# A change to a kernel

A Trainium2 kernel in Tile. Each change is traced through the code before it is run; then its result is given, and at the end why.

## The inputs

The reference program's inputs, by name, type and shape:

~~~text
x: float32 [128, 64, 256]
adj: float32 [64, 64]
L0_gnn_Wg0: float32 [256, 256]
L0_gnn_bg0: float32 [256]
L0_gnn_Wg1: float32 [256, 256]
L0_gnn_bg1: float32 [256]
L0_gnn_Wih: float32 [4, 1024, 256]
L0_gnn_Whh: float32 [4, 1024, 256]
L0_gnn_bih: float32 [4, 1024]
L0_gnn_bhh: float32 [4, 1024]
L1_gnn_W1: float32 [512, 256]
L1_gnn_b1: float32 [512]
L1_gnn_g1: float32 [512]
L1_gnn_be1: float32 [512]
L1_gnn_W2: float32 [256, 512]
L1_gnn_b2: float32 [256]
L1_gnn_g2: float32 [256]
L1_gnn_be2: float32 [256]
L2_gnn_W_lin: float32 [256, 256]
L2_gnn_W_val: float32 [256, 256]
L2_gnn_a: float32 [4, 64]
L2_gnn_W_out: float32 [256, 256]
L2_gnn_src: int32 [512]
L2_gnn_dst: int32 [512]
L3_gnn_W1: float32 [256, 128]
L3_gnn_b1: float32 [128]
L3_gnn_W2: float32 [128, 256]
L3_gnn_b2: float32 [256]
~~~

## The kernel

This version passes the check below. Parts that the changes do not touch are left out, as marked.

~~~python
from contextlib import ExitStack
import concourse.bass as bass
import concourse.tile as tile
from concourse import mybir
from concourse._compat import with_exitstack
F32 = mybir.dt.float32
I32 = mybir.dt.int32
AF = mybir.ActivationFunctionType
ALU = mybir.AluOpType
AX = mybir.AxisListType
PSUM = bass.MemoryType.PSUM
N = 64
NB = 128
D = 256
P = 128
E = 512
NT = NB * N // P
# ... lines 18 to 20 left out
LEAF = 16
# ... lines 22 to 24 left out
SWEEPS = 30
# ... lines 26 to 54 left out
def const_array():
    import numpy as np
    blocks = _const_blocks()
    at, pos = 0, {}
# ... lines 59 to 62 left out
CONST_POS = const_array()[1]
CONST_COLS = sum(w for _, w in CONST_POS.values())
def u(ap):
    return ap.bitcast(I32)
class Eigh:
    def __init__(self, tc, keep, tmp, psum, consts, ident, ones):
        self.tc, self.nc = tc, tc.nc
        self.keep, self.tmp, self.psum = keep, tmp, psum
        self.ident, self.ones = ident[:N, :N], ones[:N, :N]
        self.consts = consts
        self.junk = keep.tile([N, N], F32, tag="junk", name="junk")
    def c(self, name):
        at, w = CONST_POS[name]
        return self.consts[:, at : at + w]
    def t(self, tag, w=1, bufs=None):
        return self.tmp.tile([N, w], F32, tag=tag, name=tag, bufs=bufs)
    def ps(self, w=N, rows=N):
        return self.psum.tile([P, 512], F32, tag="eps", name="eps")[:rows, :w]
# ... lines 81 to 99 left out
    def copy(self, o, a):
        self.nc.vector.tensor_copy(o, a)
# ... lines 102 to 119 left out
    def rows_of(self, o, col, n):
        dg, ps = self.t("dg", N), self.ps(n)
# ... lines 122 to 128 left out
        ps = self.ps()
        self.nc.tensor.transpose(ps, x, self.ident)
        self.copy(o, ps)
    def leaves(self, dcol, e, d16, e16, Z, flip):
# ... lines 133 to 135 left out
        self.nc.vector.tensor_reduce(m1, drow, AX.X, ALU.max, apply_absolute_value=True)
# ... lines 137 to 156 left out
        dr, er = self.t("dr", LEAF), self.t("er", LEAF)
# ... lines 158 to 168 left out
        L = LEAF
# ... lines 170 to 180 left out
    def ql_step(self, d, e, Z, flip, neg):
        L = LEAF
        iota = self.c("iota")[:, :L]
        T = self.t
# ... lines 185 to 236 left out
        for i in range(L - 2, -1, -1):
# ... lines 238 to 241 left out
            M, rM, f4 = T("M"), T("rM"), T("f4")
# ... lines 243 to 273 left out
        np_, ql = T("np"), T("ql", L)
# ... lines 275 to 278 left out
        a, c, x1, x2, sm, df, rt, r1, r2 = (
# ... lines 280 to 303 left out
        cc, ct, same, one = (T(k) for k in ("vcc", "vct", "vsame", "vone"))
# ... lines 305 to 367 left out
    def merge(self, n, Qbd, dcol, erow, Qout, lam):
        T, nc = self.t, self.nc
        diag, same = self.c(f"diag{n}"), self.c(f"same{n}")
# ... lines 371 to 383 left out
        drow, rank, cmp, eq = T("drow", N)[:, :n], T("rank"), T("cmp", N)[:, :n], T("eq", N)[:, :n]
# ... lines 385 to 394 left out
        ps = self.ps(n)
# ... lines 396 to 398 left out
        QT = T("mQT", N)
        self.transposed(QT, Qbd)
        ps = self.ps(n)
# ... lines 402 to 408 left out
        ps = self.ps(n)
# ... lines 410 to 412 left out
        self.nc.vector.tensor_reduce(m1, ds, AX.X, ALU.max, apply_absolute_value=True)
# ... lines 414 to 422 left out
        keep = T("keep", N, bufs=1)[:, :n]
# ... lines 424 to 499 left out
        mid, den, sm, ng = T("mid"), T("den", N)[:, :n], T("smr"), T("ng")
# ... lines 501 to 520 left out
        for _ in range(80):
# ... lines 522 to 533 left out
        num, dn = T("num", N)[:, :n], T("dnm", N)[:, :n]
# ... lines 535 to 569 left out
        S = T("S", N)[:, :n]
        self.block_transpose(S, V, n)
        bd, bt = T("bd", N), T("bt", N)
        self.blocks(bd, qo[:, 0, :], n, grp)
        self.transposed(bt, bd)
        ps = self.ps(n)
# ... lines 576 to 589 left out
    def from_leaves(self, d16, e16, Z, flip, e, QT, U, UT):
        k = self.keep
        self.leaf_ql(d16, e16, Z, flip)
        bd = k.tile([N, N], F32, tag="gqbd", name="gqbd")
        Q32 = k.tile([N, 32], F32, tag="gq32", name="gq32")
        Q64 = k.tile([N, 2, N], F32, tag="gq64", name="gq64")
        dcol, lam, lam2 = (k.tile([N, 1], F32, tag=t, name=t) for t in ("gdcol", "glam", "glam2"))
        self.blocks(bd, Z, LEAF, self.c("leaf"))
        self.dot(dcol, d16, self.c("d16"))
        self.merge(32, bd, dcol, e, Q32, lam)
        self.blocks(bd, Q32, 32, self.c("grp32"))
        self.merge(64, bd, lam, e, Q64[:, 0, :], lam2)
        self.products(QT, Q64, U, UT)
# ... lines 603 to 609 stand in the diff
        for _ in range(3):
            if w == 1:
                self.stt(a, y, h, y, ALU.mult, ALU.mult)
            else:
                self.mul(a, y, h)
# ... lines 615 to 620 stand in the diff
        self.stt(o, h, 2.0, y, ALU.mult, ALU.mult)
    def tridiagonal(self, A0, QT, e, dcol):
        gt, idn = self.c("gt"), self.ident
        H = self.keep.tile([N, N], F32, tag="Hh", name="Hh")
        self.copy(H, idn)
        AR, W = self.t("AR", 2 * N), self.t("W", 2 * N)
        ps = self.ps(N)
        self.mm(ps, A0[:, 0:1].to_broadcast([N, N]), idn)
        self.copy(AR[:, :N], A0)
        self.copy(AR[:, N:], ps)
        self.copy(W[:, N:], idn)
        for i in range(N - 2):
            A, R = AR[:, :N], AR[:, N:]
# ... lines 634 to 646 left out
            yield
# ... lines 648 to 650 left out
            bm, k, uc = self.t("bm"), self.t("kk"), self.t("uc")
# ... lines 652 to 656 left out
            self.copy(H[:, i : i + 1], idn[:, i : i + 1])
            self.mul(uc, uc, k)
            self.stt(H[:, i + 1 :], R[:, i + 1 :], uc, idn[:, i + 1 :], ALU.mult, ALU.add)
            yield
# ... lines 661 to 688 stand in the diff
        for t in (DE, CS, GA, P_, RP, Xn, En):
            v.memset(t, 0.0)
# ... lines 691 to 693 left out
        def first(s):
# ... lines 695 to 698 left out
            self.tt(NG[:, s, : L - 1], E2[:, : L - 1], ab[:, : L - 1], ALU.is_ge)
            self.stt(act[:, : L - 1], NG[:, s, : L - 1], 100.0, iox, ALU.mult, ALU.add)
            v.tensor_reduce(LA[:, s : s + 1], act[:, : L - 1], AX.X, ALU.min)
        for s in range(SWEEPS):
# ... lines 703 to 708 left out
            pr, r3 = T("qpr", 3 * L).rearrange("p (k j) -> p k j", k=3), T("qr3", 3)
# ... lines 710 to 723 left out
            G, C = GA[:, s, :], CS[:, 0, s, :]
# ... lines 725 to 729 left out
            for i in range(L - 2, lo - 1, -1):
# ... lines 731 to 739 left out
                if i % 2 == 0:
                    yield
            S = CS[:, 1, s, :]
            j, j1 = slice(lo, L - 1), slice(lo + 1, L - 1)
            self.mul(S[:, j], RP[:, j], C[:, j])
            self.mul(S[:, j], S[:, j], E2[:, j])
            self.tt(Xn[:, lo + 1 :], D[:, lo : L - 1], G[:, lo : L - 1], ALU.add)
            self.put(Xn[:, lo:], oh[:, lo:], sh.to_broadcast([N, L - lo]))
            self.tt(Xn[:, lo:], Xn[:, lo:], G[:, lo:], ALU.subtract)
# ... lines 749 to 751 left out
            self.tt(P_[:, j1], P_[:, j1], En[:, j1], ALU.add)
            self.mul(En[:, j], S[:, j], P_[:, j])
# ... lines 754 to 760 stand in the diff
        v.tensor_reduce(bad, f[:, :, : L - 1], AX.XY, ALU.max)
# ... lines 762 to 770 stand in the diff
        self.stt(Q[:, :, : L - 1], GA[:, :, : L - 1], 4.0, GA[:, :, 1:], ALU.mult, ALU.mult)
        self.put(one[:, :, : L - 1], GE[:, :, : L - 1], Q[:, :, : L - 1])
        for s in range(SWEEPS):
            self.mul(SG[:, s + 1, : L - 1], SG[:, s, : L - 1], one[:, s, : L - 1])
            if s % 8 == 7:
                yield
        for k in range(2):
            v.memset(f, 1.0 - k)
            self.put(f, GE, CS[:, k])
            self.rsqrt(Q, f)
            self.mul(CS[:, k], f, Q)
            yield
        S = CS[:, 1, :, : L - 1]
        self.stt(S, S, -4.0, SG[:, :SWEEPS, : L - 1], ALU.mult, ALU.mult)
# ... lines 785 to 814 left out
    def last_pair(self, D, el, flip, l2):
        T, L = self.t, LEAF
        dl, dn = D[:, L - 2 : L - 1], D[:, L - 1 : L]
        a, c, x1, x2, sm, df, rt, r1, r2 = (
# ... lines 819 to 841 left out
        cc, ct, same, one = (T(k) for k in ("vcc", "vct", "vsame", "vone"))
# ... lines 843 to 873 left out
    def merge_fast(self, n, Qbd, dcol, erow, Qout, lam, bad):
        T, v = self.t, self.nc.vector
        diag, same, grp = self.c(f"diag{n}"), self.c(f"same{n}"), self.c(f"grp{n}")
        W = lambda tag, bufs=None: T(tag, N, bufs=bufs)[:, :n]
# ... lines 878 to 888 left out
        dg, sel, sb = W("dg"), T("sel", N), T("selb", N)
# ... lines 890 to 892 left out
        ps = self.ps(2 * N).rearrange("p (k i) -> p k i", k=2)[:, :, :n]
# ... lines 894 to 899 left out
        dr, zr = dz[:, 0, :], dz[:, 1, :]
        tol, mx, small, keep, zk, z2 = T("tol"), T("mm1"), W("small"), W("keep", 1), W("zk", 1), W("zsq")
        v.tensor_reduce(mx, dz, AX.XY, ALU.max, apply_absolute_value=True)
# ... lines 903 to 942 left out
        mid, lo, hw, org, sm, ng, right = (T(k, bufs=1) for k in ("mid", "lo", "hw", "org", "smr", "ng", "right"))
# ... lines 944 to 962 left out
        for it in range(80):
# ... lines 964 to 973 left out
        DT, num, dn = W("DT"), W("num"), W("dnm")
# ... lines 975 to 993 left out
        ps = self.ps(n)
# ... lines 995 to 1006 left out
        S, bd, bt = W("S"), T("bd", N), T("bt", N)
# ... lines 1008 to 1011 left out
        ps = self.ps(n)
        self.mm(ps, bt, S)
        self.copy(Qout, ps)
    def steps(self, A, U, UT):
        k = self.keep
        kt = lambda tag, shape: k.tile([N] + shape, F32, tag=tag, name=tag)
        QT, e, dcol = kt("QT", [2, N]), kt("e", [N]), kt("dcol", [1])
        d16, e16, Z0, flip = kt("d16", [LEAF]), kt("e16", [LEAF]), kt("Z0", [LEAF]), kt("flip", [1])
        bad = kt("bad", [1])
        self.state = d16, e16, Z0, flip, e, QT
        self.bad = bad
        self.nc.vector.memset(e, 0.0)
        yield from self.tridiagonal(A, QT[:, 0, :], e, dcol)
        self.leaves(dcol, e, d16, e16, Z0, flip)
        yield
# ... lines 1027 to 1032 stand in the diff
            self.ts(bd[:, g * LEAF : (g + 1) * LEAF], Z, self.c("half")[:, g : g + 1], ALU.mult)
        self.dot(dcol, self.keep_d, self.c("d16"))
        yield
        yield from self.merge_fast(32, bd, dcol, e, Q32, lam, bad)
        self.blocks(bd, Q32, 32, self.c("grp32"))
        yield
        yield from self.merge_fast(64, bd, lam, e, Q64[:, 0, :], lam2, bad)
        self.products(QT, Q64, U, UT)
def inv_sqrt(nc, pool, o, h):
    s = pool.tile(list(h.shape), F32, tag="is_s", name="is_s")
    r = pool.tile(list(h.shape), F32, tag="is_r", name="is_r")
    nc.scalar.activation(s, h, AF.Sqrt)
    nc.vector.reciprocal(r, s)
    nc.vector.tensor_tensor(r, r, h, ALU.mult)
    nc.vector.tensor_tensor(r, r, s, ALU.add)
    nc.vector.reciprocal(r, r)
    nc.vector.tensor_scalar(o, r, 2.0, None, ALU.mult)
class Norm:
    def __init__(self, nc, pool, X, n):
        self.nc, self.pool, self.X, self.n = nc, pool, X, n
# ... lines 1053 to 1064 left out
    def flush(self):
# ... lines 1066 to 1069 left out
        inv_sqrt(nc, self.pool, rs[:, :n], v[:, :n])
        for k, t in enumerate(self.todo):
            x = self.X[:, t, :]
# ... lines 1073 to 1075 left out
def tile_adj_resnorm(ctx: ExitStack, tc: tile.TileContext, I: dict, out: bass.AP, layers: int = 4):
    nc = tc.nc
    v, s, te = nc.vector, nc.scalar, nc.tensor
    const = ctx.enter_context(tc.tile_pool(name="const", bufs=1))
    def load(name, shape, src, eng=nc.sync, dtype=F32):
        t = const.tile(shape, dtype, tag=name, name=name)
# ... lines 1082 to 1100 stand in the diff
    WE = sum(w for _, w in EDGE)
    dram = ctx.enter_context(tc.tile_pool(name="dram", bufs=1, space=bass.MemoryType.DRAM))
    edge_d = dram.tile([P, WE], F32, tag="edge_d", name="edge_d")
    def edge_tables(t):
        at, o = 0, {}
        for name, w in EDGE:
# ... lines 1107 to 1113 stand in the diff
        GG, lg, kp, br, ES, ED = edge_tables(edge_s)
        pmod = gt_("pmod", [P, 1])
# ... lines 1116 to 1122 stand in the diff
        ec, ecf = gt_("ec", [P, 2, 4], I32), gt_("ecf", [P, 2, 4])
# ... lines 1124 to 1130 stand in the diff
        nc.gpsimd.iota(ic, pattern=[[P, 4]], base=0, channel_multiplier=1)
        v.tensor_copy(icf, ic)
        kr, kc, cmp, rank = gt_("kr", [P, E]), gt_("kc", [P, 4]), gt_("cmp_", [P, E]), gt_("rank_", [P, 4])
        v.scalar_tensor_tensor(kr, ef[:, 0, :], float(E), itf, ALU.mult, ALU.add)
        v.scalar_tensor_tensor(kc, ecf[:, 0, :], float(E), icf, ALU.mult, ALU.add)
        PM = gt_("PM", [P, 4, E])
        for k in range(4):
            v.tensor_scalar(cmp, kr, kc[:, k : k + 1], None, ALU.is_lt)
            v.tensor_reduce(rank[:, k : k + 1], cmp, AX.X, ALU.add)
# ... lines 1140 to 1153 stand in the diff
                          start=(k == 0), stop=(k == 3))
        v.tensor_copy(sc_.rearrange("p k w -> p (k w)"), ps[:, :8])
        for k in range(4):
            for w, o in enumerate((ES, ED)):
                v.tensor_scalar(o[:, k, :], iot, sc_[:, k, w : w + 1], None, ALU.is_equal)
# ... lines 1159 to 1245 stand in the diff
        s.dma_start(bh, I["bhh"])
        v.tensor_tensor(bl, bl, bh, ALU.add)
        b0c = lw.tile([P, 2], F32, tag="b0c", name="b0c")
        s.dma_start(b0c, I["bg0"].rearrange("o (c p) -> p (o c)", p=P))
        b2c = lw.tile([P, D], F32, tag="b2c", name="b2c")
        s.dma_start(b2c, I["bg1"].partition_broadcast(P).rearrange("p o d -> p (o d)"))
        negc = lw.tile([P, 2, N], F32, tag="negc", name="negc")
        b0w = lw.tile([P, 2, P], F32, tag="b0w", name="b0w")
        rs = lw.tile([P, 1], F32, tag="rs", name="rs")
        ps = pp.tile([P, 512], F32, tag="ps", name="ps")
        te.matmul(ps[:, :P], ones, bda, start=True, stop=True)
        for c in range(2):
            v.tensor_scalar(negc[:, c, :], ps[:, :N], b0c[:, c : c + 1], -1.0, ALU.mult, ALU.mult)
            v.tensor_scalar(b0w[:, c, :], ones, b0c[:, c : c + 1], None, ALU.mult)
        ps = pp.tile([P, 512], F32, tag="ps", name="ps")
        te.matmul(ps[:, :1], bda, ones[:, 0:1], start=True, stop=True)
        v.tensor_copy(rs, ps[:, :1])
        ps = pp.tile([P, 512], F32, tag="ps", name="ps")
# ... lines 1264 to 1312 stand in the diff
                M = (b1 - b0) * nw * TG
                at = lambda c, k: hn[:, c, b0:b1, k : k + (nw - 1) * p + 1 : p, :]
                cst_ = l0.tile([P, 2, 512], F32, tag="lc", name="lc", bufs=2)
                hst = None
                for k in range(p):
                    gates = {}
# ... lines 1319 to 1337 stand in the diff
                        v.tensor_tensor(cs2, gi, gg, ALU.mult)
                    else:
                        v.tensor_tensor(gi, gi, gg, ALU.mult)
                        v.tensor_tensor(cs2, cs2, gates[1][:, :, :M], ALU.mult)
                        v.tensor_tensor(cs2, cs2, gi, ALU.add)
                    s.activation(gg, cs2, AF.Tanh)
                    if k < p - 1:
                        hst = l0.tile([P, 2, 512], F32, tag="lh", name="lh", bufs=2)
                        v.tensor_tensor(hst[:, :, :M], go, gg, ALU.mult)
                    else:
                        wb = lambda a, c: a[:, c, :].rearrange("p (b w j) -> p b w j", w=nw, j=TG)
                        for c in range(2):
                            v.tensor_tensor(at(c, k), wb(go, c), wb(gg, c), ALU.mult)
# ... lines 1351 to 1371 stand in the diff
            eng.dma_start(t, src)
            return t
        w1 = lload("w1", [P, 2, 512], kio(I["W1T"]))
        w2 = lload("w2", [P, 4, D], kio(I["W2T"]))
        vec1 = lload("vec1", [P, 3, 4], I["vec1"], s)
        vec2 = lload("vec2", [P, 3, 2], I["vec2"], s)
        NQ = NT // 4
        Y = lw.tile([P, NQ, 2, 512], F32, tag="Y", name="Y")
        st1 = lw.tile([P, 4, NQ, 6], F32, tag="st1", name="st1")
        st2 = lw.tile([P, 2, NQ, 6], F32, tag="st2", name="st2")
        xd = [dram.tile([P, 4, D], F32, tag=f"xd{q}", name=f"xd{q}") for q in range(NQ)]
        def affine(tag, st, vec, n):
            mv = sm.tile([P, n, 2], F32, tag=tag + "mv", name=tag + "mv")
# ... lines 1385 to 1401 left out
        for q in range(NQ):
            nc.sync.dma_start(xd[q], xq(q))
            at = sm.tile([P, 2, 512], F32, tag="at", name="at")
            for k in range(2):
                ps = pp.tile([P, 512], F32, tag="ps", name="ps")
                for j in range(4):
                    te.matmul(ps[:, j * P : (j + 1) * P], X[:, q * 4 + j, k * P : (k + 1) * P], bdah,
                              start=True, stop=True)
                s.copy(at[:, k, :], ps)
            for c in range(4):
                ps = pp.tile([P, 512], F32, tag="ps", name="ps")
                for k in range(2):
# ... lines 1414 to 1419 stand in the diff
            for c in (2, 3, 0, 1):
                s.activation(h[:, c, :], first(q, c), AF.Relu, bias=sh1[:, c : c + 1], scale=sc1[:, c : c + 1])
            nc.sync.dma_start(xq(q), xd[q])
            for c in range(2):
                ps = pp.tile([P, 512], F32, tag="ps", name="ps")
                for k in range(4):
# ... lines 1426 to 1435 stand in the diff
            for j in range(4):
                ps = pp.tile([P, 512], F32, tag="ps", name="ps")[:, :D]
                for c in range(2):
                    te.transpose(ps[:, c * P : (c + 1) * P], y[:, c, j * P : (j + 1) * P], ident)
                ln.add(q * 4 + j, ps)
    if layers == 2:
        return finish()
# ... lines 1443 to 1449 stand in the diff
        GG, lg, kp, br, ES, ED = edge_tables(edge_s)
        heads = lw.tile([P, P], F32, tag="heads", name="heads")
        s.dma_start(heads, I["heads"])
        acol = lw.tile([P, 2], F32, tag="acol", name="acol")
        s.dma_start(acol, I["acol"])
        wq = lw.tile([P, 2, D + 4], F32, tag="wq", name="wq")
        wv = lw.tile([P, 2, D], F32, tag="wv", name="wv")
        nc.sync.dma_start(wq[:, :, :D], kio(I["WqvT"])[:, :, :D])
        nc.sync.dma_start(wv, kio(I["WqvT"])[:, :, D:])
        wo = lw.tile([P, 2, D], F32, tag="wo", name="wo")
        nc.sync.dma_start(wo, kio(I["WoT"]))
        ah = lw.tile([P, 2, 2], F32, tag="ah", name="ah")
# ... lines 1462 to 1465 left out
        ps = pp.tile([P, 512], F32, tag="m", name="m")
# ... lines 1467 to 1471 left out
        ps = pp.tile([P, 512], F32, tag="m", name="m")
# ... lines 1473 to 1489 left out
        def scores(half):
            xv = []
            sc = [pc.tile([P, 512], F32, tag="sc", name="sc") for _ in range(2)]
            for tt in range(HT):
                t = half * HT + tt
                ps = pp.tile([P, 512], F32, tag="m", name="m")
                for c in range(2):
                    te.transpose(ps[:, c * P : (c + 1) * P], X[:, t, c * P : (c + 1) * P], ident)
                xT = sm.tile([P, 2, P], F32, tag="xT", name="xT")
                v.tensor_copy(xT.rearrange("p c n -> p (c n)"), ps[:, :D])
                pq = pp.tile([P, 512], F32, tag="m", name="m")[:, : D + 4]
                pv = pp.tile([P, 512], F32, tag="m", name="m")[:, :D]
                for c in range(2):
                    te.matmul(pq, xT[:, c, :], wq[:, c, :], start=(c == 0), stop=(c == 1))
# ... lines 1504 to 1510 stand in the diff
                    v.tensor_copy(QB[half][r, :, :, 2 * tt + b], xq[r, D:].rearrange("p (c h) -> p c h", c=2))
                for c in range(2):
                    pl = [pg.tile([P, 512], F32, tag="l", name="l") for _ in range(2)]
                    for b in range(2):
                        r = slice(b * N, (b + 1) * N)
                        te.matmul(pl[b], xq[r, c * P : (c + 1) * P], GG[r, :], start=True, stop=True)
                    for b in range(2):
                        hb = 2 * tt + b
                        xs = sm.tile([P, E], F32, tag="xs", name="xs", bufs=4)
                        if b == 0 or tt % 4:
                            s.activation(xs, pl[b], AF.Relu)
# ... lines 1522 to 1535 stand in the diff
                v.tensor_tensor(e, e, f, ALU.subtract)
                s.activation(e, e, AF.Exp)
                v.tensor_tensor_scan(f, kf, e, 0.0, ALU.mult, ALU.add)
# ... lines 1539 to 1542 left out
                for k in range(4):
                    te.transpose(ps[:, k * P : (k + 1) * P], e[:, k * P : (k + 1) * P], ident)
                s.copy(at[:, :, c], ps.rearrange("p (k h b) -> p k h b", k=4, h=2))
            return at
        def weights(at):
            av = at.rearrange("p k c h (t b) -> p k (c h) t b", b=2)
            for s0 in range(0, N, 4):
                ps = pg.tile([P, 512], F32, tag="l", name="l")
                for i in range(4):
                    so = sm.tile([P, 4, N], F32, tag="so", name="so", bufs=4)
                    nc.gpsimd.tensor_tensor(so, ED, ES[:, :, s0 + i : s0 + i + 1].to_broadcast([P, 4, N]), ALU.mult)
                    for k in range(4):
                        for b in range(2):
                            te.matmul(ps[b * N : (b + 1) * N, i * P : (i + 1) * P], so[:, k, :], av[:, k, :, :, b],
                                      start=(k == 0), stop=(k == 3))
                v.tensor_copy(M2[:, :, :, s0 : s0 + 4], ps.rearrange("p (i h t) -> p h t i", i=4, h=4))
        def values(half, xv):
            for t0 in range(0, HT, 2):
                yT = sm.tile([P, 2, 2, P], F32, tag="yT", name="yT")
                for b in range(2):
                    r = slice(b * N, (b + 1) * N)
                    py = pp.tile([P, 512], F32, tag="m", name="m")
                    for i in range(2):
                        for h in range(4):
                            o = i * P + (h // 2) * N
                            te.matmul(py[(h % 2) * N : (h % 2 + 1) * N, o : o + N],
                                      xv[t0 + i][r, h * N : (h + 1) * N], M2[r, h, t0 + i, :], start=True, stop=True)
                    (s.copy if b else v.tensor_copy)(yT[:, :, :, r], py[:, :D].rearrange("p (i c n) -> p i c n", i=2, c=2))
                for i in range(2):
                    po = pp.tile([P, 512], F32, tag="m", name="m")[:, :D]
                    for c in range(2):
                        te.matmul(po, yT[:, i, c, :], wo[:, c, :], start=(c == 0), stop=(c == 1))
                    ln.add(half * HT + t0 + i, po)
        for half in range(2):
            sc, xv = scores(half)
            weights(softmax(sc))
# ... lines 1579 to 1586 stand in the diff
        w2 = lw.tile([P, D], F32, tag="w32", name="w32")
        nc.sync.dma_start(w2, I["W32"])
        b1 = lw.tile([P, 1], F32, tag="b31", name="b31")
        s.dma_start(b1, I["b31"])
        b2 = lw.tile([1, D], F32, tag="b32", name="b32")
        s.dma_start(b2, I["b32"])
        ln = Norm(nc, sm, X, 4)
        ov = out.rearrange("(t b) n d -> (b n) t d", b=2)
        for q in range(NT // 4):
            ag = sm.tile([P, 2, 512], F32, tag="ag", name="ag")
            for k in range(2):
                ps = pp.tile([P, 512], F32, tag="ps", name="ps")
                for j in range(4):
                    te.matmul(ps[:, j * P : (j + 1) * P], X[:, q * 4 + j, k * P : (k + 1) * P], bdu,
                              start=True, stop=True)
                v.tensor_copy(ag[:, k, :], ps)
            ps = pp.tile([P, 512], F32, tag="ps", name="ps")
# ... lines 1604 to 1608 left out
                ps = pp.tile([P, 512], F32, tag="ps", name="ps")[:, :D]
# ... lines 1610 to 1613 left out
                ps = pp.tile([P, 512], F32, tag="ps", name="ps")[:, :D]
# ... lines 1615 to 1617 left out
def host_arrays(i):
# ... lines 1619 to 1623 left out
    pp = np.arange(P)
# ... lines 1625 to 1671 left out
~~~

## The check

Each version is built for the chip and then run in the instruction-level simulator with its race detector on. The run must end, and the outputs must be finite and agree with the reference within bounds. A version can fail by a data race, a semaphore race, a deadlock, NaN or inf, wrong values, a read of memory that it has not written, or a refusal by the build. The simulator fills memory that was never written with NaN and refuses most reads of bytes that still belong to an earlier tile. Tile gives a tile its slot at its first write; tiles of one tag take their slots in the order in which the code first writes them, while other ready work may be reordered; a deadlock over slots is found when the kernel is built.

## Change 1, to the kernel above

~~~diff
--- before.py
+++ after.py
@@ -603,7 +603,7 @@
 class FastEigh(Eigh):
     def rsqrt(self, y, h):
         w = y.free_size()
-        a = self.t("rq_a", w)
+        a = self.t("rq_a", w) if w <= 64 else self.qt("qone", [w])
         if len(h.shape) > 2:
             a = a.rearrange("p (a b) -> p a b", b=h.shape[2])
         self.ts(u(y), u(h), -0.5, ALU.mult, float(0x5F3759DF), ALU.add)
@@ -615,6 +615,8 @@
                 self.mul(a, a, y)
             self.ts(a, a, -0.5, ALU.mult, 1.5, ALU.add)
             self.mul(y, y, a)
+    def qt(self, tag, shape):
+        return self.ql.tile([N] + shape, F32, tag=tag, name=tag)
     def twice_sqrt(self, o, h):
         y = self.t("ts_y", h.free_size())
         self.rsqrt(y, h)
@@ -661,28 +663,29 @@
             ps = self.ps(2 * N)
             self.mm(ps[:, :N], A, H)
             self.mm(ps[:, N:], H, W[:, N:])
+            yield
             W = self.t("W", 2 * N)
             self.copy(W, ps)
-            yield
             ps = self.ps(2 * N)
             self.mm(ps[:, :N], H, W[:, :N])
             self.mm(ps[:, N:], W[:, i + 1 : i + 2].to_broadcast([N, N]), H)
+            yield
             AR = self.t("AR", 2 * N)
             self.copy(AR, ps)
-            yield
         self.dot(dcol, AR[:, :N], idn)
         self.copy(e[:, N - 2 : N - 1], AR[:, 2 * N - 1 : 2 * N])
         self.copy(QT, W[:, N:])
     def leaf_ql_fast(self, d16, e16, flip, Z, bad):
         L, T, v = LEAF, self.t, self.nc.vector
         keep = lambda tag, shape: self.keep.tile([N] + shape, F32, tag=tag, name=tag)
+        big = self.qt
         DE = keep("DE", [3, L])
         D, DF, E2 = (DE[:, k, :] for k in range(3))
         self.keep_d = D
-        CS = keep("CS", [2, SWEEPS, L])
-        GA = keep("GA", [SWEEPS, L])
-        GE = keep("GE", [SWEEPS, L])
-        NG = keep("NG", [SWEEPS + 1, L])
+        CS = big("CS", [2, SWEEPS, L])
+        GA = big("GA", [SWEEPS, L])
+        GE = big("GE", [SWEEPS, L])
+        NG = big("NG", [SWEEPS + 1, L])
         LA = keep("LA", [SWEEPS + 1])
         P_, RP, Xn, En = (keep(k, [L]) for k in ("qP", "qRP", "qX", "qE"))
         io, iox = self.c("iota")[:, :L], self.c("iotax")
@@ -754,7 +757,7 @@
             self.put(E2[:, j], ge[:, j], En[:, j])
             yield
         first(SWEEPS)
-        f = T("qf", SWEEPS * L, bufs=1).rearrange("p (s j) -> p s j", j=L)
+        f = big("qf", [SWEEPS, L])
         b1, b2 = T("qb1"), T("qb2")
         self.tt(f[:, :, 0], LA[:, :SWEEPS], self.c("start"), ALU.is_lt)
         self.mul(f[:, :, 1 : L - 1], NG[:, :SWEEPS, 1 : L - 1], GE[:, :, 1 : L - 1])
@@ -762,9 +765,9 @@
         self.ts(b1, LA[:, SWEEPS : SWEEPS + 1], 99.0, ALU.is_lt)
         self.tt(bad, bad, b1, ALU.max)
         yield
-        SG = T("qSG", (SWEEPS + 1) * L, bufs=1).rearrange("p (s j) -> p s j", j=L)
-        Q = T("qQ", SWEEPS * L, bufs=1).rearrange("p (s j) -> p s j", j=L)
-        one = T("qone", SWEEPS * L, bufs=1).rearrange("p (s j) -> p s j", j=L)
+        SG = big("qSG", [SWEEPS + 1, L])
+        Q = big("qQ", [SWEEPS, L])
+        one = big("qone", [SWEEPS, L])
         self.half_sign(GA, GA)
         self.half_sign(SG[:, 0, :], e16)
         v.memset(one, 1.0)
@@ -1027,6 +1030,7 @@
         Z = kt("Z", [LEAF])
         self.copy(Z, Z0)
         yield from self.leaf_ql_fast(d16, e16, flip, Z, bad)
+        self.ql_done = True
         bd, Q32, Q64 = kt("qbd", [N]), kt("q32", [32]), kt("q64", [2, N])
         lam, lam2 = kt("lam", [1]), kt("lam2", [1])
         for g in range(2):
@@ -1082,19 +1086,15 @@
         eng.dma_start(t, src)
         return t
     ident = load("ident", [P, P], I["ident"])
-    cst = load("cst", [N, CONST_COLS], I["consts"])
     bda = const.tile([P, P], F32, tag="bda", name="bda")
     v.memset(bda, 0.0)
     for b in range(2):
         nc.sync.dma_start(bda[b * N : (b + 1) * N, b * N : (b + 1) * N], I["adjT"])
+    adj = load("adj", [N, N], I["adj"], s)
+    cst = load("cst", [N, CONST_COLS], I["consts"], nc.gpsimd)
     X = const.tile([P, NT, D], F32, tag="X", name="X")
     xt = I["x"].rearrange("(t b) n d -> (b n) t d", b=2)
-    for g in range(8):
-        (nc.sync if g % 2 else nc.gpsimd).dma_start(X[:, 8 * g : 8 * g + 8, :], xt[:, 8 * g : 8 * g + 8, :])
-    adj = load("adj", [N, N], I["adj"], s)
     kio = lambda w: w.rearrange("(k p) f -> p k f", p=P)
-    wg0 = load("wg0", [P, 2, D], kio(I["Wg0"]), s)
-    wg1 = load("wg1", [P, 2, D], kio(I["Wg1"]), s)
     ones = const.tile([P, P], F32, tag="ones", name="ones")
     v.memset(ones, 1.0)
     EDGE = (("GG", E), ("lg", E), ("kp", E + 1), ("br", E + 1), ("ES", 4 * N), ("ED", 4 * N))
@@ -1107,7 +1107,58 @@
             o[name] = t[:, at : at + w]
             at += w
         return [o[k] for k in ("GG", "lg", "kp", "br")] + [o[k].rearrange("p (k n) -> p k n", n=N) for k in ("ES", "ED")]
-    with tc.tile_pool(name="gk", bufs=1) as gk, tc.tile_pool(name="gp", bufs=2, space=PSUM) as gp:
+    bdah = const.tile([P, P], F32, tag="bdah", name="bdah")
+    bdu = const.tile([P, P], F32, tag="bdu", name="bdu")
+    bdut = const.tile([P, P], F32, tag="bdut", name="bdut")
+    ek = ctx.enter_context(tc.tile_pool(name="ek", bufs=1))
+    et = ctx.enter_context(tc.tile_pool(name="et", bufs=1))
+    eps = ctx.enter_context(tc.tile_pool(name="eps", bufs=1, space=PSUM))
+    def col(tag):
+        return ek.tile([P, 1], F32, tag=tag, name=tag)
+    def psum(rows, w):
+        return eps.tile([P, 512], F32, tag="eps", name="eps")[:rows, :w]
+    cs_, deg, dg, jk = col("cs_"), col("deg"), col("dg"), ek.tile([P, P], F32, tag="jk", name="jk")
+    v.tensor_reduce(cs_, bda, AX.X, ALU.add)
+    ps = psum(P, 1)
+    te.matmul(ps, bda, ones[:, 0:1], start=True, stop=True)
+    v.tensor_tensor(deg, ps, cs_, ALU.add)
+    v.tensor_tensor(jk, bda, ident, ALU.mult)
+    v.tensor_reduce(dg, jk, AX.X, ALU.add)
+    v.tensor_tensor(deg, deg, dg, ALU.subtract)
+    deg1, dinv, dv = col("deg1"), col("dinv"), ek.tile([P, P], F32, tag="dv_", name="dv_")
+    v.tensor_scalar(deg1, deg, 1.0, None, ALU.add)
+    inv_sqrt(nc, et, dinv, deg1)
+    v.tensor_scalar(dv, ident, dinv, None, ALU.mult)
+    ps = psum(P, P)
+    te.matmul(ps, ones, dv, start=True, stop=True)
+    v.tensor_tensor(jk, bda, ident, ALU.add)
+    v.scalar_tensor_tensor(bdah, jk, dinv, ps, ALU.mult, ALU.mult)
+    dpos, A = col("dpos"), ek.tile([N, N], F32, tag="A", name="A")
+    v.tensor_scalar(dpos, deg, 0.0, None, ALU.is_gt)
+    v.tensor_scalar(deg1, deg, 1e-30, None, ALU.max)
+    inv_sqrt(nc, et, dinv, deg1)
+    v.tensor_tensor(dinv, dinv, dpos, ALU.mult)
+    v.tensor_scalar(dv, ident, dinv, None, ALU.mult)
+    dr = psum(N, N)
+    te.matmul(dr, ones[:N, :N], dv[:N, :N], start=True, stop=True)
+    ps = psum(N, N)
+    te.transpose(ps, adj, ident[:N, :N])
+    v.tensor_tensor(A, adj, ps, ALU.add)
+    v.tensor_scalar(jk[:N, :N], ident[:N, :N], deg[:N], None, ALU.mult)
+    v.scalar_tensor_tensor(A, A, -0.5, jk[:N, :N], ALU.mult, ALU.add)
+    v.scalar_tensor_tensor(A, A, dinv[:N], dr, ALU.mult, ALU.mult)
+    U = ek.tile([P, N], F32, tag="U", name="U")
+    UT = ek.tile([P, N], F32, tag="UT", name="UT")
+    fast = FastEigh(tc, ek, et, eps, cst, ident, ones)
+    pieces = fast.steps(A, U, UT) if layers > 3 else iter(())
+    owed = [0.0]
+    fast.ql_done = layers < 4
+    def pump(n):
+        owed[0] += n
+        while owed[0] >= 1:
+            owed[0] -= 1
+            next(pieces, None)
+    def sort_edges(gk, gp):
         def gt_(tag, shape, dtype=F32, bufs=None):
             return gk.tile(shape, dtype, tag=tag, name=tag, bufs=bufs)
         edge_s = gt_("edge_s", [P, WE])
@@ -1116,7 +1167,7 @@
         s.dma_start(pmod, I["pmod"])
         iot = gt_("iot", [P, N])
         nc.gpsimd.dma_start(iot, I["iota"])
-        ei, ef = gt_("ei", [P, 2, E], I32), gt_("ef", [P, 2, E])
+        ei, ef = gt_("PM", [P, 2, E], I32), gt_("ef", [P, 2, E])
         for k, name in enumerate(("src", "dst")):
             nc.gpsimd.dma_start(ei[:, k, :], I[name].partition_broadcast(P))
         v.tensor_copy(ef, ei)
@@ -1124,7 +1175,7 @@
         for k, name in enumerate(("src", "dst")):
             nc.gpsimd.dma_start(ec[:, k, :], I[name].rearrange("(k p) -> p k", p=P))
         v.tensor_copy(ecf, ec)
-        it, itf = gt_("it", [P, E], I32), gt_("itf", [P, E])
+        it, itf = gt_("row0", [P, E], I32), gt_("itf", [P, E])
         nc.gpsimd.iota(it, pattern=[[1, E]], base=0, channel_multiplier=0)
         v.tensor_copy(itf, it)
         ic, icf = gt_("ic", [P, 4], I32), gt_("icf", [P, 4])
@@ -1140,14 +1191,14 @@
             v.tensor_scalar(PM[:, k, :], itf, rank[:, k : k + 1], None, ALU.is_equal)
         row = [gt_(f"row{w}", [P, E]) for w in range(2)]
         for w in range(2):
-            ps = gp.tile([P, 512], F32, tag="gp", name="gp")
+            ps = gp.tile([P, 512], F32, tag="ps", name="ps")
             for k in range(4):
                 lb = gt_("lb", [P, P], bufs=2)
                 v.tensor_scalar(lb, ones, ecf[:, w, k : k + 1], None, ALU.mult)
                 te.matmul(ps, lb, PM[:, k, :], start=(k == 0), stop=(k == 3))
             v.tensor_copy(row[w], ps)
         sc_ = gt_("sc_", [P, 4, 2])
-        ps = gp.tile([P, 512], F32, tag="gp", name="gp")
+        ps = gp.tile([P, 512], F32, tag="ps", name="ps")
         for j in range(4):
             for k in range(4):
                 te.matmul(ps[:, 2 * j : 2 * j + 2], PM[:, k, j * P : (j + 1) * P], ecf[:, :, k],
@@ -1159,87 +1210,44 @@
         v.memset(kp, 0.0)
         v.tensor_tensor(kp[:, 1:E], row[0][:, 1:], row[0][:, : E - 1], ALU.is_equal)
         v.tensor_scalar(br, kp, 1.0, 1e30, ALU.subtract, ALU.mult)
-        OS, OD = gt_("OS", [P, E]), gt_("OD", [P, E])
+        OS, OD = gt_("kr", [P, E]), gt_("OD", [P, E])
         v.tensor_scalar(OS, row[0], pmod, None, ALU.is_equal)
         v.tensor_scalar(OD, row[1], pmod, None, ALU.is_equal)
         v.tensor_tensor(GG, OS, OD, ALU.add)
-        ps = gp.tile([P, 512], F32, tag="gp", name="gp")
+        ps = gp.tile([P, 512], F32, tag="ps", name="ps")
         te.matmul(ps[:N, :], adj, OS[:N, :], start=True, stop=True)
-        pick = gt_("pick", [N, E])
+        pick = gt_("cmp_", [P, E])[:N]
         v.tensor_tensor(pick, ps[:N, :], OD[:N, :], ALU.mult)
-        ps = gp.tile([P, 512], F32, tag="gp", name="gp")
+        ps = gp.tile([P, 512], F32, tag="ps", name="ps")
         te.matmul(ps, ones[:N, :], pick, start=True, stop=True)
-        v.tensor_scalar(cmp, ps, 1e-8, None, ALU.add)
-        s.activation(lg, cmp, AF.Ln)
+        v.tensor_scalar(OD, ps, 1e-8, None, ALU.add)
+        s.activation(lg, OD, AF.Ln)
         nc.sync.dma_start(edge_d, edge_s)
-    bdah = const.tile([P, P], F32, tag="bdah", name="bdah")
-    bdu = const.tile([P, P], F32, tag="bdu", name="bdu")
-    bdut = const.tile([P, P], F32, tag="bdut", name="bdut")
-    with tc.tile_pool(name="ek", bufs=1) as ek, tc.tile_pool(name="et", bufs=2) as et, tc.tile_pool(
-        name="eps", bufs=6, space=PSUM
-    ) as eps:
-        def col(tag):
-            return ek.tile([P, 1], F32, tag=tag, name=tag)
-        def psum(rows, w):
-            return eps.tile([P, 512], F32, tag="eps", name="eps")[:rows, :w]
-        cs_, deg, dg, jk = col("cs_"), col("deg"), col("dg"), ek.tile([P, P], F32, tag="jk", name="jk")
-        v.tensor_reduce(cs_, bda, AX.X, ALU.add)
-        ps = psum(P, 1)
-        te.matmul(ps, bda, ones[:, 0:1], start=True, stop=True)
-        v.tensor_tensor(deg, ps, cs_, ALU.add)
-        v.tensor_tensor(jk, bda, ident, ALU.mult)
-        v.tensor_reduce(dg, jk, AX.X, ALU.add)
-        v.tensor_tensor(deg, deg, dg, ALU.subtract)
-        deg1, dinv, dv = col("deg1"), col("dinv"), ek.tile([P, P], F32, tag="dv_", name="dv_")
-        v.tensor_scalar(deg1, deg, 1.0, None, ALU.add)
-        inv_sqrt(nc, et, dinv, deg1)
-        v.tensor_scalar(dv, ident, dinv, None, ALU.mult)
-        ps = psum(P, P)
-        te.matmul(ps, ones, dv, start=True, stop=True)
-        v.tensor_tensor(jk, bda, ident, ALU.add)
-        v.scalar_tensor_tensor(bdah, jk, dinv, ps, ALU.mult, ALU.mult)
-        dpos, A = col("dpos"), ek.tile([N, N], F32, tag="A", name="A")
-        v.tensor_scalar(dpos, deg, 0.0, None, ALU.is_gt)
-        v.tensor_scalar(deg1, deg, 1e-30, None, ALU.max)
-        inv_sqrt(nc, et, dinv, deg1)
-        v.tensor_tensor(dinv, dinv, dpos, ALU.mult)
-        v.tensor_scalar(dv, ident, dinv, None, ALU.mult)
-        dr = psum(N, N)
-        te.matmul(dr, ones[:N, :N], dv[:N, :N], start=True, stop=True)
-        ps = psum(N, N)
-        te.transpose(ps, adj, ident[:N, :N])
-        v.tensor_tensor(A, adj, ps, ALU.add)
-        v.tensor_scalar(jk[:N, :N], ident[:N, :N], deg[:N], None, ALU.mult)
-        v.scalar_tensor_tensor(A, A, -0.5, jk[:N, :N], ALU.mult, ALU.add)
-        v.scalar_tensor_tensor(A, A, dinv[:N], dr, ALU.mult, ALU.mult)
-        U = ek.tile([P, N], F32, tag="U", name="U")
-        UT = ek.tile([P, N], F32, tag="UT", name="UT")
-        if layers > 3:
-            fast = FastEigh(tc, ek, et, eps, cst, ident, ones)
-            for _ in fast.steps(A, U, UT):
-                pass
-            again = ek.tile([1, 1], I32, tag="again", name="again")
-            ps = psum(1, 1)
-            te.matmul(ps, fast.bad, ones[:N, 0:1], start=True, stop=True)
-            v.tensor_scalar(again, ps, 0.0, None, ALU.is_gt)
-            with tc.For_i(0, nc.values_load(again[0:1, 0:1], min_val=0, max_val=1)):
-                with tc.tile_pool(name="gk2", bufs=1) as gk2, tc.tile_pool(name="gt2", bufs=2) as gt2:
-                    Eigh(tc, gk2, gt2, eps, cst, ident, ones).from_leaves(*fast.state, U, UT)
-            for bd, m in ((bdu, U), (bdut, UT)):
-                v.memset(bd, 0.0)
-                for b in range(2):
-                    r = slice(b * N, (b + 1) * N)
-                    v.tensor_copy(bd[r, r], m[r, :])
-    with tc.tile_pool(name="lw", bufs=1) as lw, tc.tile_pool(name="l0", bufs=1) as l0, tc.tile_pool(
+    with tc.tile_pool(name="eq", bufs=1) as fast.ql, tc.tile_pool(name="lw", bufs=1) as lw, tc.tile_pool(
         name="l0s", bufs=2
-    ) as sm, tc.tile_pool(name="l0p", bufs=3, space=PSUM) as pp, tc.tile_pool(name="l0q", bufs=5, space=PSUM) as pq:
+    ) as sm, tc.tile_pool(
+        name="l0c", bufs=1
+    ) as lc, tc.tile_pool(name="l0p", bufs=2, space=PSUM) as pp, tc.tile_pool(
+        name="l0r", bufs=1, space=PSUM
+    ) as pr, tc.tile_pool(name="l0q", bufs=4, space=PSUM) as pq:
         G = 4 * D
-        wih = lw.tile([P, 4, 2, G], F32, tag="wih", name="wih")
-        whh = lw.tile([P, 3, 2, G], F32, tag="whh", name="whh")
-        for p in range(4):
-            nc.sync.dma_start(wih[:, p], kio(I["WihT"][p]))
-            if p:
-                nc.gpsimd.dma_start(whh[:, p - 1], kio(I["WhhT"][p]))
+        TG, BG = 8, 16
+        W = TG * P
+        def load_x(g):
+            for q in range(2):
+                t0 = g * TG + q * 4
+                nc.sync.dma_start(X[:, t0 : t0 + 4, :], xt[:, t0 : t0 + 4, :])
+        def weights(p):
+            w = lw.tile([P, 4, G], F32, tag="w", name="w", bufs=2)
+            nc.sync.dma_start(w[:, 0:2, :], kio(I["WihT"][p - 1]))
+            if p > 1:
+                nc.sync.dma_start(w[:, 2:4, :], kio(I["WhhT"][p - 1]))
+            return w
+        load_x(0)
+        wg0 = lw.tile([P, 2, D], F32, tag="wg0", name="wg0")
+        s.dma_start(wg0, kio(I["Wg0"]))
+        wg1 = lw.tile([P, 2, D], F32, tag="wg1", name="wg1")
+        s.dma_start(wg1, kio(I["Wg1"]))
         bl = lw.tile([P, 4, 8], F32, tag="bl", name="bl")
         bh = lw.tile([P, 4, 8], F32, tag="bh", name="bh")
         s.dma_start(bl, I["bih"])
@@ -1264,49 +1272,43 @@
         for c in range(2):
             te.matmul(ps[:, :D], b0w[:, c, :], wg1[:, c, :], start=(c == 0), stop=(c == 1))
         v.scalar_tensor_tensor(b2c, ps[:, :D], rs, b2c, ALU.mult, ALU.add)
-        TG, BG = 8, 16
-        W = TG * P
         ln = Norm(nc, sm, X, TG)
         def convolve(g):
-            axT = l0.tile([P, 2, W], F32, tag="ay", name="axT")
+            H = lc.tile([P, 2, W], F32, tag="H", name="H", bufs=2)
             for q in range(2):
+                axT = lc.tile([P, 2, 512], F32, tag="ay", name="axT")
                 for k in range(2):
                     ps = pp.tile([P, 512], F32, tag="ps", name="ps")
                     for j in range(4):
                         te.matmul(ps[:, j * P : (j + 1) * P], X[:, g * TG + q * 4 + j, k * P : (k + 1) * P],
                                   bda, start=True, stop=True)
-                    s.copy(axT[:, k, q * 512 : (q + 1) * 512], ps)
-            h1 = l0.tile([P, 2, W], F32, tag="h1", name="h1")
-            for q in range(2):
+                    s.copy(axT[:, k, :], ps)
+                h1 = lc.tile([P, 2, 512], F32, tag="h1", name="h1")
                 for c in range(2):
                     ps = pp.tile([P, 512], F32, tag="ps", name="ps")
                     for k in range(2):
-                        te.matmul(ps, wg0[:, k, c * P : (c + 1) * P], axT[:, k, q * 512 : (q + 1) * 512],
-                                  start=(k == 0), stop=(k == 1))
+                        te.matmul(ps, wg0[:, k, c * P : (c + 1) * P], axT[:, k, :], start=(k == 0), stop=(k == 1))
                     v.tensor_tensor(
-                        h1[:, c, q * 512 : (q + 1) * 512].rearrange("p (b n) -> p b n", n=N),
-                        ps.rearrange("p (b n) -> p b n", n=N),
+                        h1[:, c, :].rearrange("p (b n) -> p b n", n=N), ps.rearrange("p (b n) -> p b n", n=N),
                         negc[:, c, None, :].to_broadcast([P, 8, N]), ALU.max)
-            y2 = l0.tile([P, TG, D], F32, tag="ay", name="y2")
-            for j in range(0, TG, 2):
-                ps = pp.tile([P, 512], F32, tag="ps", name="ps")
-                for i in range(2):
-                    for k in range(2):
-                        te.matmul(ps[:, i * D : (i + 1) * D], h1[:, k, (j + i) * P : (j + i + 1) * P], wg1[:, k, :],
-                                  start=(k == 0), stop=(k == 1))
-                v.tensor_tensor(y2[:, j : j + 2, :], ps.rearrange("p (i d) -> p i d", i=2),
-                                b2c[:, None, :].to_broadcast([P, 2, D]), ALU.add)
-            H = l0.tile([P, 2, W], F32, tag="H", name="H", bufs=2)
-            for q in range(2):
+                y2 = lc.tile([P, 4, D], F32, tag="ay", name="y2")
+                for j in range(0, 4, 2):
+                    ps = pp.tile([P, 512], F32, tag="ps", name="ps")
+                    for i in range(2):
+                        for k in range(2):
+                            te.matmul(ps[:, i * D : (i + 1) * D], h1[:, k, (j + i) * P : (j + i + 1) * P],
+                                      wg1[:, k, :], start=(k == 0), stop=(k == 1))
+                    v.tensor_tensor(y2[:, j : j + 2, :], ps.rearrange("p (i d) -> p i d", i=2),
+                                    b2c[:, None, :].to_broadcast([P, 2, D]), ALU.add)
                 for c in range(2):
                     ps = pp.tile([P, 512], F32, tag="ps", name="ps")
                     for j in range(4):
-                        te.matmul(ps[:, j * P : (j + 1) * P], y2[:, q * 4 + j, c * P : (c + 1) * P], bda,
+                        te.matmul(ps[:, j * P : (j + 1) * P], y2[:, j, c * P : (c + 1) * P], bda,
                                   start=True, stop=True)
                     s.activation(H[:, c].rearrange("p (m j) -> p j m", j=TG)[:, q * 4 : q * 4 + 4, :],
                                  ps.rearrange("p (j m) -> p j m", j=4), AF.Relu)
             return H
-        def windows(H, p):
+        def windows(l0, H, p, w):
             nw = N // p
             hn = H.rearrange("p c (b n j) -> p c b n j", b=2, j=TG)
             for b0, b1 in ((0, 1), (1, 2)) if p == 1 else ((0, 2),):
@@ -1319,19 +1321,20 @@
                     for gt in (0, 1, 3, 2):
                         if gt == 1 and k == 0:
                             continue
-                        gates[gt] = l0.tile([P, 2, 512], F32, tag="gate", name="gate", bufs=6)
+                        gates[gt] = l0.tile([P, 2, 512], F32, tag="gate", name="gate", bufs=5)
                         for c in range(2):
                             o = gt * 2 + c
                             ps = pq.tile([P, 512], F32, tag="pq", name="pq")[:, :M]
                             for kk in range(2):
-                                te.matmul(ps, wih[:, p - 1, kk, o * P : (o + 1) * P], at(kk, k),
+                                te.matmul(ps, w[:, kk, o * P : (o + 1) * P], at(kk, k),
                                           start=(kk == 0), stop=(k == 0 and kk == 1))
                             if k:
                                 for kk in range(2):
-                                    te.matmul(ps, whh[:, p - 2, kk, o * P : (o + 1) * P], hst[:, kk, :M],
+                                    te.matmul(ps, w[:, 2 + kk, o * P : (o + 1) * P], hst[:, kk, :M],
                                               start=False, stop=(kk == 1))
                             s.activation(gates[gt][:, c, :M], ps, AF.Tanh if gt == 2 else AF.Sigmoid,
                                          bias=bl[:, p - 1, o : o + 1])
+                            pump(0.95)
                     cs2 = cst_[:, :, :M]
                     gi, gg, go = (gates[q][:, :, :M] for q in (0, 2, 3))
                     if k == 0:
@@ -1351,21 +1354,32 @@
         def residual(g, H):
             hj = H.rearrange("p c (m j) -> p c j m", j=TG)
             for j in range(TG):
-                ps = pp.tile([P, 512], F32, tag="ps", name="ps")[:, :D]
+                ps = pr.tile([P, 512], F32, tag="pr", name="pr")[:, :D]
                 for c in range(2):
                     te.transpose(ps[:, c * P : (c + 1) * P], hj[:, c, j, :], ident)
                 ln.add(g * TG + j, ps)
-        for g in range(NT // TG):
-            H = convolve(g)
-            for p in range(1, 5):
-                windows(H, p)
-            residual(g, H)
+        H = convolve(0)
+        load_x(1)
+        with tc.tile_pool(name="gk", bufs=1) as gk:
+            sort_edges(gk, pp)
+        with tc.tile_pool(name="l0g", bufs=1) as l0:
+            for g in range(NT // TG):
+                for p in range(1, 5):
+                    windows(l0, H, p, weights(p))
+                done = H
+                if g < NT // TG - 1:
+                    if g < NT // TG - 2:
+                        load_x(g + 2)
+                    H = convolve(g + 1)
+                residual(g, done)
+        while not fast.ql_done:
+            next(pieces)
     def finish():
         nc.sync.dma_start(out.rearrange("(t b) n d -> (b n) t d", b=2), X)
     if layers == 1:
         return finish()
     with tc.tile_pool(name="l1w", bufs=1) as lw, tc.tile_pool(name="l1s", bufs=2) as sm, tc.tile_pool(
-        name="l1p", bufs=8, space=PSUM
+        name="l1p", bufs=7, space=PSUM
     ) as pp, tc.tile_pool(name="l1d", bufs=1, space=bass.MemoryType.DRAM) as dram:
         def lload(name, shape, src, eng=nc.sync):
             t = lw.tile(shape, F32, tag=name, name=name)
@@ -1414,6 +1428,7 @@
                     te.matmul(ps, w1[:, k, c * P : (c + 1) * P], at[:, k, :], start=(k == 0), stop=(k == 1))
                 v.bn_stats(st1[:, c, q, :], ps)
                 s.copy(first(q, c), ps)
+            pump(2)
         sc1, sh1 = affine("n1", st1, vec1, 4)
         for q in range(NQ):
             h = sm.tile([P, 4, 512], F32, tag="h", name="h")
@@ -1426,10 +1441,11 @@
                     te.matmul(ps, w2[:, k, c * P : (c + 1) * P], h[:, k, :], start=(k == 0), stop=(k == 3))
                 v.bn_stats(st2[:, c, q, :], ps)
                 v.tensor_copy(Y[:, q, c, :], ps)
+            pump(2)
         sc2, sh2 = affine("n2", st2, vec2, 2)
         ln = Norm(nc, sm, X, 8)
         for q in range(NQ):
-            y = sm.tile([P, 2, 512], F32, tag="y", name="y")
+            y = sm.tile([P, 2, 512], F32, tag="at", name="y")
             for c in range(2):
                 s.activation(y[:, c, :], Y[:, q, c, :], AF.Identity,
                              bias=sh2[:, c : c + 1], scale=sc2[:, c : c + 1])
@@ -1443,7 +1459,7 @@
     HB = NB // 2
     HT = NT // 2
     with tc.tile_pool(name="l2w", bufs=1) as lw, tc.tile_pool(name="l2s", bufs=2) as sm, tc.tile_pool(
-        name="l2p", bufs=3, space=PSUM
+        name="l2p", bufs=2, space=PSUM
     ) as pp, tc.tile_pool(name="l2g", bufs=3, space=PSUM) as pg, tc.tile_pool(name="l2c", bufs=2, space=PSUM) as pc:
         edge_s = lw.tile([P, WE], F32, tag="edge_s", name="edge_s")
         nc.sync.dma_start(edge_s, edge_d)
@@ -1504,7 +1520,7 @@
                     te.matmul(pv, xT[:, c, :], wv[:, c, :], start=(c == 0), stop=(c == 1))
                 xq = sm.tile([P, D + 4], F32, tag="xq", name="xq", bufs=3)
                 s.copy(xq, pq)
-                xv.append(sm.tile([P, D], F32, tag="xv", name="xv", bufs=HT + 8))
+                xv.append(sm.tile([P, D], F32, tag="xv", name="xv", bufs=HT + 2))
                 v.tensor_copy(xv[-1], pv)
                 for b in range(2):
                     r = slice(b * N, (b + 1) * N)
@@ -1522,14 +1538,15 @@
                         else:
                             v.tensor_scalar(xs, pl[b], 0.0, None, ALU.max)
                         te.matmul(sc[c], az[:, c, N - 1 - hb : 3 * N - 1 - hb], xs, start=(hb == 0), stop=False)
+                pump(2)
             for c in range(2):
                 te.matmul(sc[c], QB[half][:, c].rearrange("p h b -> p (h b)"), GG, start=False, stop=True)
             return sc, xv
         def softmax(sc):
             at = sm.tile([P, 4, 2, 2, HB], F32, tag="at", name="at", bufs=1)
             for c in range(2):
-                e = sm.tile([P, E], F32, tag="se", name="se")
-                f = sm.tile([P, E], F32, tag="sf", name="sf")
+                e = sm.tile([P, E], F32, tag="se", name="se", bufs=1)
+                f = sm.tile([P, E], F32, tag="sf", name="sf", bufs=1)
                 v.tensor_tensor(e, sc[c], lg, ALU.add)
                 v.tensor_tensor_scan(f, bf, e, -1e30, ALU.add, ALU.max)
                 v.tensor_tensor_scan(f[:, ::-1], bb[:, ::-1], f[:, ::-1], -1e30, ALU.add, ALU.max)
@@ -1579,8 +1596,22 @@
             values(half, xv)
     if layers == 3:
         return finish()
+    for _ in pieces:
+        pass
+    again = ek.tile([1, 1], I32, tag="again", name="again")
+    ps = psum(1, 1)
+    te.matmul(ps, fast.bad, ones[:N, 0:1], start=True, stop=True)
+    v.tensor_scalar(again, ps, 0.0, None, ALU.is_gt)
+    with tc.For_i(0, nc.values_load(again[0:1, 0:1], min_val=0, max_val=1)):
+        with tc.tile_pool(name="gk2", bufs=1) as gk2, tc.tile_pool(name="gt2", bufs=2) as gt2:
+            Eigh(tc, gk2, gt2, eps, cst, ident, ones).from_leaves(*fast.state, U, UT)
+    for bd, m in ((bdu, U), (bdut, UT)):
+        v.memset(bd, 0.0)
+        for b in range(2):
+            r = slice(b * N, (b + 1) * N)
+            v.tensor_copy(bd[r, r], m[r, :])
     with tc.tile_pool(name="l3w", bufs=1) as lw, tc.tile_pool(name="l3s", bufs=2) as sm, tc.tile_pool(
-        name="l3p", bufs=8, space=PSUM
+        name="l3p", bufs=7, space=PSUM
     ) as pp:
         w1 = lw.tile([P, 2, P], F32, tag="w31", name="w31")
         nc.sync.dma_start(w1, kio(I["W31"]))
~~~

### Trace

1. Hunks in order.
   - `rsqrt`: scratch `a` for w > 64 moves to tag `qone` of `self.ql`; `qt` is added.
   - `tridiagonal`: yields move between the matmuls into `eps` tiles and their copies.
   - `leaf_ql_fast`: CS, GA, GE, NG, qf, qSG, qQ, qone move to pool `eq`.
   - `steps`: sets `ql_done`.
   - Loads: `cst` goes to the gpsimd queue, `adj` moves earlier; the X, wg0 and wg1 loads leave the prologue.
   - The normalisation prologue moves to the front: `ek`, `et` with bufs 2 to 1, `eps` with bufs 6 to 1, all live to the end; `pump` is new.
   - `sort_edges`: tags PM, row0, kr, cmp_ are shared; PSUM comes from tag `ps` of `pp`.
   - Layer 0: pools eq, lw, l0s, l0c, l0p(2), l0r(1), l0q(4), l0g; weights are streamed with 2 buffers; `H`, `ay`, `h1` are resized; gates go 6 to 5; the group loop is pipelined.
   - Layer 1: l1p 8 to 7, `y` shares tag `at`, pumps. Layer 2: l2p 3 to 2, `xv` HT+2, se and sf bufs 1, pumps. Before layer 3: the `again` fallback moves there; l3p 8 to 7.

2. `rsqrt` and `qone`. The two calls `self.rsqrt(Q, f)` have w = 30·16 = 480, so `a` takes the slot of `one`. The printed reads of `one` are in `self.mul(SG[:, s + 1, : L - 1], SG[:, s, : L - 1], one[:, s, : L - 1])`, s = 0..29, all before `self.rsqrt(Q, f)`. The first write of `a` therefore follows the release of `one`. The second call, k = 1, follows the last use of the first `a`. Lines 785 to 814 are left out, so a later read of `one` cannot be checked. The view `a.rearrange("p (a b) -> p a b", b=16)` gives 30 by 16, as `f` has.

3. `fast.ql` is bound in the `with` line of layer 0, before any `pump`. `while not fast.ql_done: next(pieces)` runs inside that `with`, so the `qt` tiles of the QL phase are requested before `eq` closes. With layers < 4, `ql_done` starts True and `pieces` is empty. This closes.

4. PSUM totals: layer 0 has 1 + 2 + 1 + 4 = 8 banks; layer 1 has 1 + 7; layer 2 has 1 + 2 + 3 + 2; layer 3 has 1 + 7. Eight 2 KiB banks exist per partition, as the Trainium skill's PSUM page gives. The count fits, at the price of a single `eps` slot.

5. Can every user of that slot live with one? Prologue uses, taken in order:
   - `ps = psum(P, 1)`; the matmul writes it; `v.tensor_tensor(deg, ps, cs_, ALU.add)` reads it. Released.
   - `ps = psum(P, P)`; `te.matmul(ps, ones, dv, ...)`; read by the `bdah` line. Released.
   - `dr = psum(N, N)`; `te.matmul(dr, ones[:N, :N], dv[:N, :N], start=True, stop=True)` takes the slot.
   - `ps = psum(N, N)`; `te.transpose(ps, adj, ident[:N, :N])` is the next first write of tag `eps`.
   - `v.tensor_tensor(A, adj, ps, ALU.add)` reads `ps`.
   - `v.scalar_tensor_tensor(A, A, -0.5, jk[:N, :N], ...)` rewrites A.
   - `v.scalar_tensor_tensor(A, A, dinv[:N], dr, ALU.mult, ALU.mult)` is the read of `dr`.

6. Does anything free `dr` before the transpose writes? `psum` returns `eps.tile([P, 512], F32, tag="eps", name="eps")` with no `bufs`, so the pool's 1 applies. The slot is released once all accessors of `dr` are done, the last `scalar_tensor_tensor` included. That instruction reads A, which the previous line wrote from the A that `v.tensor_tensor(A, adj, ps, ALU.add)` wrote. That add needs the transpose, and the transpose needs the slot. The cycle is transpose → slot of `dr` → last read of `dr` → A → add → transpose.

7. Could reordering escape it? First writes of one tag keep code order, so `dr` is written before `ps`. Even a swapped order would let `ps` be drained first, but that order is not available. The dependence through A is a true data dependence, so no schedule removes it. With the old `bufs=6` the two tiles took two slots. The build cannot place the transpose: a deadlock.

8. Remaining places, briefly. `tridiagonal` with its moved yields: one `ps` is written, then copied after the yield. The code pumped in between uses pq, pp, pr, pg and pc, not `eps`, so the held slot blocks nobody. `W = self.t("W", 2 * N)` with one slot waits for readers of the old W, which are the matmuls into the `ps` being copied; that closes. Old `AR` is read by `self.mm(ps[:, :N], A, H)` and the H update before the new `AR` is written.

9. `sort_edges` tags. `ei` (PM) is last read by `v.tensor_copy(ef, ei)`, before the PM writes. `it` (row0) is last read into `itf`. `kr` and `cmp` are last read in the rank loop, before OS and `pick`. `OD` is rewritten after `pick` has read it. `pick` is written on `[:N]` rows and read only there. Each closes.

10. Layer 0 tiles. `axT` and `y2` share `ay`: `axT` is last read by the wg0 matmuls, and `y2` needs h1, which needs those; no cycle. `H` has two slots, for `done` and the next H; group g+2's H waits for `residual(g)`, already coded earlier. Four gates are live at most for k > 0, within 5. `xs` for 32 tiles in `xv` has 34 slots. The matmul operand `w` for p = 1 reads rows 0:2 only, and `if k` is never true there, so the unwritten half is not read.

11. Correction to step 10: the tile with 34 slots is `xv` itself; `xs` keeps bufs 4.

12. Other fault types. X is loaded for group 0 and group 1 before their `convolve`, and `load_x(g + 2)` runs g = 0..5, covering groups 2..7. `bda` and `adj` are written before the prologue reads them. An SBUF total cannot be formed from the printed lines.

13. Weighing. The only certain fault is in the prologue: `dr` still awaits its reader when `ps` needs the single `eps` slot. It holds on every schedule and is found when the kernel is built, ahead of any simulated access. A refusal for space is possible but nothing printed shows it. The forecast is a deadlock over the `eps` slot.

Verdict before the run: it deadlocks (chance of passing: 3 in 100).

### Result

The version deadlocked.

~~~text
DeadlockException: Deadlock detected!
Tile qt_6702 (needed by I-6703, InstTensorCopy from kernel.py::101) is waiting for a slot of tag 'qt' (without tag= or offset=, a tile's tag is its name) of pool 'et' (bufs=1); all of that tag's slots are held by qt_6419.
Tile ddm_15365 (needed by I-15368, InstMemset from kernel.py::944) is waiting for a slot of tag 'ddm' (without tag= or offset=, a tile's tag is its name) of pool 'et' (bufs=1); all of that tag's slots are held by ddm_14097.
Tile num_16129 (needed by I-16154, InstMemset from kernel.py::980) is waiting for a slot of tag 'num' (without tag= or offset=, a tile's tag is its name) of pool 'et' (bufs=1); all of that tag's slots are held by num_15085.
Tile dnm_16130 (needed by I-16156, InstTensorScalarPtr from kernel.py::89) is waiting for a slot of tag 'dnm' (without tag= or offset=, a tile's tag is its name) of pool 'et' (bufs=1); all of that tag's slots are held by dnm_15086.
Tile eps_130 (needed by I-131, InstMatmult from kernel.py::1145) is waiting for a slot of tag 'eps' (without tag= or offset=, a tile's tag is its name) of pool 'eps' (bufs=1); all of that tag's slots are held by eps_128.
If the tiles on a line above must be live at the same time, raise bufs= for their tag or give some of them another tag.
  line 1699, in kernel: with tile.TileContext(nc) as tc:
~~~

## Trying a fix

Steps 5 to 7 found this fault: on the message's last line eps_130 is the transpose's `ps`, and its holder eps_128 is `dr`. In the one `eps` slot the repair can keep only one of them live; PSUM has no bank left for `bufs=2`. The four `et` waits are likely downstream.

~~~diff
--- before.py
+++ after.py
@@ -1140,9 +1140,9 @@
     v.tensor_tensor(dinv, dinv, dpos, ALU.mult)
     v.tensor_scalar(dv, ident, dinv, None, ALU.mult)
-    dr = psum(N, N)
-    te.matmul(dr, ones[:N, :N], dv[:N, :N], start=True, stop=True)
     ps = psum(N, N)
     te.transpose(ps, adj, ident[:N, :N])
     v.tensor_tensor(A, adj, ps, ALU.add)
+    dr = psum(N, N)
+    te.matmul(dr, ones[:N, :N], dv[:N, :N], start=True, stop=True)
     v.tensor_scalar(jk[:N, :N], ident[:N, :N], deg[:N], None, ALU.mult)
     v.scalar_tensor_tensor(A, A, -0.5, jk[:N, :N], ALU.mult, ALU.add)
~~~

The add into `A` now releases `ps` before `dr` is first written, and `dr` is read by the last line that scales `A`, so one `eps` slot suffices. Values and the total of eight banks stay the same. The remaining risk is a second fault that this one hid: a tag of `et` or `eps` that needs two live tiles in a left-out line, or a late read of `one`. Nothing printed shows either, so passing is likelier than not. Chance of passing: 77 in 100.

The patched version passed the check.

The pass confirms that the `eps` cycle was the only fault that the check meets, and bears out the try's guess that the four `et` waits were downstream. The patch cures the fault: `ps` is drained before `dr` is written. It gives up no part of the change, only the old order in which the matmul into `dr` came first. No other printed place needs mending. The patched version was not run on a chip.

## Why change 1 failed

A slot is free only once every access to its tile is done, so with `bufs=1` no access to a tile may depend on a later tile of the same tag. The wait for a slot comes from Tile, which also keeps first writes of one tag in code order; the dependence through `A` comes from the kernel. Before the change `bufs=6` gave `dr` and `ps` separate slots.

On a chip. The build stops while the instructions are being ordered, so no program exists and nothing reaches a chip.

The trace in hindsight. Steps 5 to 7 decided it, and they hold. Three details are wrong. Step 1 lists `H` as resized, but it stays `[P, 2, W]` with `bufs=2` and only changes pool. Step 8 gives the readers of the old `W` as only the matmuls into the `ps` being copied, but from the second iteration on, the second pair of matmuls of the previous iteration reads it too; those come earlier in the code and need no new `W`. Step 10 names `xs` for `xv`, which step 11 corrects. None touches the verdict. The recounts hold: 1 + 2 + 1 + 4 banks in layer 0, `xv` with 32 + 2 slots, and `load_x(g + 2)` for g = 0 to 5.

The patched version differs from the failing one only in the order of five prologue lines. Its pass settles the doubt of step 13 about space, and that of step 2 about a later read of `one` in the left-out lines. Step 8 also rested partly on left-out loop lines of `tridiagonal`; the pass covers them. The trace never took up the cut of `et` to `bufs=1` for the tags `qt`, `num` and `dnm` that the message lists; the patched version keeps it and passes.

To carry over. When a pool in SBUF or PSUM is cut to `bufs=1`, check for each tile of a tag that no access to it depends on a later tile of that tag. In a deadlock message that lists several tags, look for the wait whose holder's last reader needs the waiting instruction.
